# A change to a kernel

A Trainium2 kernel in raw Bass. Each change is traced through the code before it is run; then its result is given, and at the end why.

## The inputs

From the reference program:

~~~python
kernel_name = 'mk_conv_seq_d2_conv_nchw64_r4_cb755f'
~~~

The reference program's inputs, by name, type and shape:

~~~text
x: float32 [32, 16, 56, 56]
L0_conv_beta: float32 [16]
L1_conv_w_off: float32 [27, 16, 3, 3]
L1_conv_b_off: float32 [27]
L1_conv_w: float32 [16, 16, 3, 3]
L1_conv_b: float32 [16]
L1_conv_gamma: float32 [16]
L1_conv_beta: float32 [16]
~~~

## The kernel

This version passes the check below. Parts that the changes do not touch are left out, as marked.

~~~python
import concourse.bass as bass
from concourse import mybir
from contextlib import ExitStack
B, C, H, W = 32, 16, 56, 56
O = 16
KK = 9
HW = H * W
M_ALL = B * HW
GROUPS = 4
GB = B // GROUPS
PADW = W + 2
PADHW = (H + 2) * PADW
PAIRS = B // 2
UNIT_ROWS = 4
UNITS = H // UNIT_ROWS
N_UNITS = PAIRS * UNITS
UPX = UNIT_ROWS * W
WIN = 8
N_WIN = 15
BASE_WIN = 7
STAGE_ROWS = UNIT_ROWS + 2 + WIN - 1
TOP = 64
NEAR = 2 * WIN
XT_ROWS = TOP + H + TOP
XT_ROW = XT_ROWS * C
PLANE = B * KK * HW
DENSE = PLANE // 128
DCH = 392
D_RING = 3
D_IT = DENSE // DCH // D_RING
NT = 10
KINDS = 6
TAPS_PX = KK * W
KIND = {}
KIND = {}
KIND = {}
KIND = {}
KIND = {}
KIND = {}
KIND = {}
KIND = {}
KIND = {}
KIND = {}
def program(nc, dr):
    fp32, f32r, i32 = mybir.dt.float32, mybir.dt.float32r, mybir.dt.int32
    ALU, ACT, AX = mybir.AluOpType, mybir.ActivationFunctionType, mybir.AxisListType
    def dram(name, offset, dims):
        return bass.AP(tensor=dr[name].tensor, offset=offset, ap=dims)
    def sub(tile, part, parts, offset, dims):
        pitch = tile[:].ap[0][0]
        return bass.AP(tensor=tile[:].tensor, offset=part * pitch + offset, ap=[[pitch, parts]] + dims)
    def peel(eng, count, body):
        body(0, False)
        with eng.Fori(1, count - 1) as it:
            body(it, False)
        body(count - 1, True)
    def wait(eng, sem, value):
        if not (isinstance(value, int) and value <= 0):
            eng.wait_ge(sem, value)
    outer = ExitStack()
    with outer:
        def tools(stack):
            def sb(name, cols, dt=fp32, parts=128):
                return stack.enter_context(nc.sbuf_tensor(name, [parts, cols], dt))
            def ps(name, banks=1):
                return stack.enter_context(nc.psum_tensor(name, [128, 512 * banks], fp32))
            def sem(name):
                return stack.enter_context(nc.semaphore(name))
            return sb, ps, sem
        sb, ps, sem = tools(outer)
        X = sb("X", GROUPS * HW)
        XH = sb("XH", GROUPS * PADHW)
# ... lines 73 to 77 left out
        zeros = sb("zeros", XT_ROWS * C)
        with ExitStack() as st:
            sb, ps, sem = tools(st)
            CH = 448
            IT = GROUPS * HW // CH // 2
# ... lines 83 to 100 left out
            LOADS = ((ident, "ident"), (same_image, "same_image"), (same_channel, "same_channel"), (vecs, "vecs"),
# ... lines 102 to 104 left out
            def _(sp):
                for g in range(GROUPS):
                    sp.dma_start(X[:, g * HW:(g + 1) * HW],
                                 dram("x", g * 128 * HW, [[HW, 128], [1, HW]])).then_inc(x_loaded[g], 16)
            @block.gpsimd
            def _(pool):
                pool.memset(XH[:, :], 0.0).then_inc(zeroed, 1)
                pool.memset(zeros[:, :], 0.0).then_inc(zeroed, 1)
                pool.wait_ge(zeroed, 2)
# ... lines 114 to 189 left out
            def _(pe):
                pe.wait_ge(consts_loaded, 16 * len(LOADS))
                pe.wait_ge(dve_step, 2)
                nc.tensor.matmul(ps_a[:, 0:1], same_channel[:, :], small[:, 0:1],
                                 start=True, stop=True).then_inc(pe_step, 1)
                def gram(it, last, first):
                    for b in range(2):
                        c = 2 * it + b
                        pe.wait_ge(staged, c + 1)
                        wait(pe, evacuated, c - 1)
                        for i in range(4):
                            t = nc.tensor.transpose(ps_pix[b][0:112, i * 128:(i + 1) * 128],
# ... lines 202 to 210 left out
                pe.wait_ge(dve_step, 4)
                nc.tensor.matmul(ps_b[:, 0:128], same_channel[:, :], S1[:, :], start=True, stop=True).then_inc(pe_step, 1)
                pe.wait_ge(dve_step, 10)
                nc.tensor.matmul(ps_c[:, 0:1], same_image[:, :], small[:, 2:3], start=True, stop=True).then_inc(pe_step, 1)
                pe.wait_ge(dve_step, 12)
                def newton(i, last):
                    pe.wait_ge(new_p, i + 1)
                    nc.tensor.matmul(ps_a[:, 0:128], Pm[:, :], Pm[:, :], start=True, stop=True).then_inc(products, 1)
                    nc.tensor.matmul(ps_b[:, 0:128], Pm[:, :], SN[:, :], start=True, stop=True).then_inc(products, 1)
                    pe.wait_ge(pp_ready, i + 1)
                    pe.wait_ge(act_ready, 2 * i + 2)
                    nc.tensor.matmul(ps_c[:, 0:128], PP[:, :], PS[:, :], start=True, stop=True).then_inc(products, 1)
                peel(pe, NT, newton)
        with ExitStack() as st:
            sb, ps, sem = tools(st)
            ROWS = 8
            CH = ROWS * W
            IT = H // ROWS
            xst = [sb(f"xst{i}", CH + W) for i in range(2)]
            xts = [sb(f"xts{i}", GB * ROWS * C, parts=W) for i in range(2)]
            ps_w = [ps(f"ps_w{i}") for i in range(2)]
            ps_x = [ps(f"ps_x{i}", 2) for i in range(2)]
            padded = sem("padded")
            whitened, with_beta, kept, turned, sorted_, stored_pads, stored_xh = [
                sem(n) for n in ("whitened", "with_beta", "kept", "turned", "sorted", "stored_pads", "stored_xh")]
            stored_xt = [sem(f"stored_xt{i}") for i in range(2)]
            block = st.enter_context(nc.Block())
            @block.tensor
            def _(pe):
                pe.wait_ge(padded, 2)
                def lead(c, g, yb):
                    wait(pe, with_beta, c - 1)
                    nc.tensor.matmul(ps_w[g % 2][:, 0:CH], wm[:, :], sub(X, 0, 128, g * HW + yb * CH, [[1, CH]]),
                                     start=True, stop=True).then_inc(whitened, 1)
                def body(yb, last):
                    for g in range(GROUPS):
                        c = yb * GROUPS + g
                        lead(c, g, yb)
                        pe.wait_ge(with_beta, c + 1)
                        wait(pe, sorted_, c - 1)
                        for r in range(ROWS):
                            t = nc.tensor.transpose(ps_x[g % 2][0:2 * W, r * 128:(r + 1) * 128],
                                                    xst[g % 2][:, r * W:(r + 2) * W], ident[:, :])
                        t.then_inc(turned, 1)
                peel(pe, IT, body)
            @block.scalar
            def _(act):
                def body(yb, last):
                    for g in range(GROUPS):
                        c = yb * GROUPS + g
                        act.wait_ge(whitened, c + 1)
                        wait(act, turned, c - 1)
                        wait(act, kept, c - 1)
                        nc.scalar.activation(xst[g % 2][:, 0:CH], ps_w[g % 2][:, 0:CH], ACT.Identity,
                                             bias=vecs[:, 0:1]).then_inc(with_beta, 1)
                peel(act, IT, body)
            @block.gpsimd
            def _(pool):
                for i in range(2):
                    pool.memset(xst[i][:, CH:CH + W], 0.0).then_inc(padded, 1)
                def body(yb, last):
                    for g in range(GROUPS):
                        pool.wait_ge(with_beta, yb * GROUPS + g + 1)
                        pool.tensor_copy(sub(XH, 0, 128, g * PADHW + (yb * ROWS + 1) * PADW + 1, [[PADW, ROWS], [1, W]]),
                                         xst[g % 2][:, 0:CH].rearrange("p (r w) -> p r w", w=W)).then_inc(kept, 1)
                peel(pool, IT, body)
            @block.vector
            def _(dve):
                def body(yb, last):
                    for g in range(GROUPS):
                        c = yb * GROUPS + g
                        dve.wait_ge(turned, c + 1)
                        wait(dve, stored_xt[g % 2], 16 * (yb * 2 + g // 2))
                        for h in range(2):
                            e = nc.vector.tensor_copy(
                                sub(xts[g % 2], 0, W, h * 4 * C, [[ROWS * C, GB], [C, 4], [1, C]]),
                                sub(ps_x[g % 2], 0, W, h * 512, [[C, GB], [128, 4], [1, C]]))
                        e.then_inc(sorted_, 1)
                peel(dve, IT, body)
            @block.sync
            def _(sp):
                for first in (TOP - NEAR, TOP + H):
                    sp.dma_start(dram("xt", first * C, [[XT_ROW, W], [W * XT_ROW, B], [1, NEAR * C]]),
                                 sub(zeros, 0, W, 0, [[0, B], [1, NEAR * C]])).then_inc(stored_pads, 16)
                for row in (0, H + 1):
                    sp.dma_start(dram("xh", row * PADW, [[PADHW, 128], [128 * PADHW, GROUPS], [1, PADW]]),
                                 sub(XH, 0, 128, row * PADW, [[PADHW, GROUPS], [1, PADW]])).then_inc(stored_xh, 16)
                def body(yb, last):
                    for g in range(GROUPS):
                        sp.wait_ge(sorted_, yb * GROUPS + g + 1)
                        sp.dma_start(dram("xt", g * GB * W * XT_ROW + (TOP + yb * ROWS) * C,
                                          [[XT_ROW, W], [W * XT_ROW, GB], [1, ROWS * C]]),
                                     sub(xts[g % 2], 0, W, 0, [[ROWS * C, GB], [1, ROWS * C]])).then_inc(stored_xt[g % 2], 16)
                        sp.wait_ge(kept, yb * GROUPS + g + 1)
                        sp.dma_start(dram("xh", g * 128 * PADHW + (yb * ROWS + 1) * PADW, [[PADHW, 128], [1, ROWS * PADW]]),
                                     sub(XH, 0, 128, g * PADHW + (yb * ROWS + 1) * PADW, [[1, ROWS * PADW]])
                                     ).then_inc(stored_xh, 16)
                peel(sp, IT, body)
                sp.wait_ge(stored_xh, 16 * (IT * GROUPS + 2))
                sp.wait_ge(stored_pads, 32)
                for i in range(2):
                    sp.wait_ge(stored_xt[i], 16 * IT * 2)
        with ExitStack() as st:
            sb, ps, sem = tools(st)
            ROWS = 8
            CH = ROWS * W
            NCH = H // ROWS
            SHIFTS = 3 * 2 * C
# ... lines 319 to 328 left out
            def _(sp):
                sp.dma_start(woff[:, :], dram("woff", 0, [[3 * 96, SHIFTS], [1, 3 * 96]])).then_inc(w_loaded, 16)
                sp.dma_start(boff[:, :], dram("boff", 0, [[1, 96], [1, 1]])).then_inc(w_loaded, 16)
                def body(it, last):
                    for b in range(2):
                        pair = 2 * it + b
                        wait(sp, convolved, (pair - 1) * NCH)
                        for dy in range(3):
                            sp.dma_start(sub(x3[b], dy * 2 * C, 2 * C, 0, [[1, H * PADW]]),
                                         dram("xh", pair * 2 * C * PADHW + dy * PADW,
                                              [[PADHW, 2 * C], [1, H * PADW]])).then_inc(x3_loaded[b], 16)
                peel(sp, PAIRS // 2, body)
            @block.tensor
            def _(pe):
                pe.wait_ge(w_loaded, 32)
                def body(it, last):
                    for b in range(2):
                        pair = 2 * it + b
                        pe.wait_ge(x3_loaded[b], 48 * (it + 1))
                        for ch in range(NCH):
                            n = pair * NCH + ch
                            bank = (b * NCH + ch) % 2
                            wait(pe, biased, n - 1)
                            for kx in range(3):
                                m = nc.tensor.matmul(ps_o[bank][0:96, 0:CH], woff[:, kx * 96:(kx + 1) * 96],
                                                     sub(x3[b], 0, SHIFTS, ch * ROWS * PADW + kx, [[PADW, ROWS], [1, W]]),
                                                     start=(kx == 0), stop=(kx == 2))
                            m.then_inc(convolved, 1)
                peel(pe, PAIRS // 2, body)
# ... lines 358 to 376 left out
        with ExitStack() as st:
            sb, ps, sem = tools(st)
            RPC = DCH // W
# ... lines 380 to 392 left out
            def three(tile):
                return sub(tile, 0, 128, 0, [[DCH, 3], [1, DCH]])
# ... lines 395 to 405 left out
                def lead(it, b):
                    n = D_RING * it + b
                    wait(sp, low, n - D_RING + 1)
                    for tile, off, kind in ((logit[b], 0, 2), (px[b], 0, 1), (val[b], 2 * DCH, 0)):
                        sp.dma_start(sub(tile, 0, 128, off, [[1, DCH]]),
                                     dram("om", kind * PLANE + n * DCH, [[DENSE, 128], [1, DCH]])).then_inc(loaded[b], 16)
                    sp.dma_start(grid[b][:, :], dram("grid", n * DCH, [[DENSE, 128], [1, DCH]])).then_inc(loaded[b], 16)
# ... lines 413 to 423 left out
            def _(act):
                def lead(it, b):
                    n = D_RING * it + b
                    act.wait_ge(loaded[b], 64 * (it + 1))
                    nc.scalar.activation(sub(val[b], 0, 128, DCH, [[1, DCH]]), logit[b][:, :], ACT.Sigmoid).then_inc(masked, 1)
                def store(it, b):
                    n = D_RING * it + b
                    act.wait_ge(low, n + 1)
                    act.dma_start(dram("parts", n * DCH, [[DENSE, 128], [PLANE, KINDS], [1, DCH]]),
                                  sub(parts[b], 0, 128, 0, [[DCH, KINDS], [1, DCH]]).bitcast(fp32)).then_inc(stored[b], 16)
                def tail(it, b):
                    n = D_RING * it + b
                    act.wait_ge(scaled, n + 1)
                    wait(act, stored[b], 16 * it)
                    nc.scalar.copy(part(b, 0), three(val[b])).then_inc(high, 1)
                    if b or not (isinstance(it, int) and it == 0):
                        store(it if b else it - 1, (b - 1) % D_RING)
                overlapped(act, lead, tail)
                store(D_IT - 1, D_RING - 1)
            @block.gpsimd
            def _(pool):
                def body(it, last):
                    for b in range(D_RING):
                        n = D_RING * it + b
                        pool.wait_ge(high, n + 1)
                        pool.tensor_tensor(part(b, 1), three(val[b]), part(b, 0).bitcast(fp32), ALU.subtract).then_inc(low, 1)
                peel(pool, D_IT, body)
            @block.vector
            def _(dve):
                def body(it, last):
                    for b in range(D_RING):
                        n = D_RING * it + b
                        dve.wait_ge(loaded[b], 64 * (it + 1))
                        nc.vector.tensor_tensor(px[b][:, :], px[b][:, :], grid[b][:, :], ALU.add).then_inc(summed, 1)
                        oy = sub(val[b], 0, 128, 2 * DCH, [[W, RPC], [1, W]])
                        nc.vector.tensor_reduce(sub(row_max, 0, 128, n * RPC, [[1, RPC]]), oy, axis=AX.X, op=ALU.max)
                        nc.vector.tensor_reduce(sub(row_min, 0, 128, n * RPC, [[1, RPC]]), oy, axis=AX.X,
                                                op=ALU.min).then_inc(ranged, 1)
                        dve.wait_ge(summed, n + 1)
                        dve.wait_ge(masked, n + 1)
                        nc.vector.tensor_tensor(sub(val[b], 0, 128, 0, [[1, DCH]]), sub(val[b], 0, 128, DCH, [[1, DCH]]),
                                                px[b][:, :], ALU.mult).then_inc(scaled, 1)
                peel(dve, D_IT, body)
        with ExitStack() as st:
            sb, ps, sem = tools(st)
            ROW = TAPS_PX
# ... lines 470 to 472 left out
            win_bias = sb("win_bias", N_WIN)
            conv_w = sb("conv_w", KK * 32)
            conv_b = sb("conv_b", 1)
            stage = [[sb(f"stage{b}{i}", STAGE_ROWS * C) for i in range(2)] for b in range(2)]
            rows = [sb(f"rows{b}", KK * UPX, f32r) for b in range(2)]
            plus = [sb(f"plus{b}", ROW) for b in range(2)]
            tent_x = [sb(f"tent_x{b}", ROW) for b in range(2)]
            dist_y = [sb(f"dist_y{b}", 2 * ROW) for b in range(2)]
            G = [sb(f"G{b}", 2 * UNIT_ROWS * ROW) for b in range(2)]
            res = [sb(f"res{b}", UPX // 2) for b in range(2)]
# ... lines 483 to 489 left out
                sem(n) for n in ("x_spread", "y_spread", "plus_ready", "tent_ready", "dist_ready", "dist_capped",
                                 "sampled", "weighted", "reduced", "res_ready")]
            res_stored = [sem(f"res_stored{b}") for b in range(2)]
            LOADS = ((sel32, "sel"), (win_bias, "win_bias"), (conv_w, "conv_w"), (conv_b, "conv_b"))
            IT = N_UNITS // 2
            block = st.enter_context(nc.Block())
            def place(eng, it, b):
                pair, u = it // (UNITS // 2), (it % (UNITS // 2)) * 2 + b
                return (pair, u) if isinstance(it, int) else (eng.snap(pair), eng.snap(u))
            def load_unit(eng, b, pair, u, win):
                for i in range(2):
                    eng.dma_start(sub(stage[b][i], 64 * i, W, 0, [[1, STAGE_ROWS * C]]),
                                  dram("xt", (pair * 2 + i) * W * XT_ROW + (TOP - 1 + u * UNIT_ROWS + WIN * win - 60) * C,
                                       [[XT_ROW, W], [1, STAGE_ROWS * C]])).then_inc(stage_loaded[b], 16)
            def load_rows(eng, b, pair, u):
                for i in range(2):
                    eng.dma_start(sub(rows[b], KINDS * i, KINDS, 0, [[UPX, KK], [1, UPX]]).bitcast(fp32),
                                  dram("parts", (pair * 2 + i) * KK * HW + u * UPX,
                                       [[PLANE, KINDS], [HW, KK], [1, UPX]])).then_inc(rows_loaded[b], 16)
            def conv_rows(b, pair, u):
                for j in range(4):
# ... lines 511 to 513 left out
            def taps(b, q):
                return sub(rows[b], 0, 128, q * W, [[UPX, KK], [1, W]])
            @block.sync
            def _(sp):
                sp.wait_ge(cleared, 6)
                def store(it, b):
                    where = place(sp, it, b)
                    sp.wait_ge(res_ready, 2 * it + b + 1)
                    for dst, src in conv_rows(b, *where):
                        sp.dma_start(dst, src).then_inc(res_stored[b], 16)
                def body(it, last):
                    for b in range(2):
                        n = 2 * it + b
                        pair, u = place(sp, it, b)
                        wait(sp, sampled, 2 * UNIT_ROWS * (n - 1))
                        load_unit(sp, b, pair, u, BASE_WIN)
                        wait(sp, y_spread, UNIT_ROWS * (n - 1))
                        load_rows(sp, b, pair, u)
                        if not (isinstance(it, int) and it == 0):
# ... lines 533 to 535 left out
                    store(IT - 1, b)
                for b in range(2):
                    sp.wait_ge(res_stored[b], 64 * IT)
            @block.gpsimd
            def _(pool):
                for b in range(2):
                    for i in range(2):
                        pool.memset(stage[b][i][:, :], 0.0).then_inc(cleared, 1)
                    pool.memset(rows[b][:, :].bitcast(fp32), 0.0).then_inc(cleared, 1)
            def stream(eng, lead, work, after=None):
                lead(0, 0, 0)
                def body(it, last):
                    for b in range(2):
                        for q in range(UNIT_ROWS):
                            wrap = q == UNIT_ROWS - 1
                            if not (last and b == 1 and wrap):
                                lead(it + (1 if wrap and b else 0), (1 - b) if wrap else b, (q + 1) % UNIT_ROWS)
                            work(it, b, q)
                            if after and q == 1 and not (isinstance(it, int) and it == 0 and b == 0):
                                after(it - 1 + b, 1 - b)
                peel(eng, IT, body)
                if after:
                    after(IT - 1, 1)
            @block.tensor
            def _(pe):
                pe.wait_ge(cast, 1)
                pe.wait_ge(consts_loaded, 16 * len(LOADS))
                def lead(it, b, q):
                    r = (2 * it + b) * UNIT_ROWS + q
                    if q == 0:
                        pe.wait_ge(rows_loaded[b], 32 * (it + 1))
                    wait(pe, plus_ready, r)
                    nc.tensor.matmul(ps_p[:, 0:ROW], sel_plus, taps(b, q), start=True, stop=True)
                    wait(pe, tent_ready, r)
                    nc.tensor.matmul(ps_m[:, 0:ROW], sel_minus, taps(b, q), start=True, stop=True).then_inc(x_spread, 1)
                    wait(pe, dist_ready, r)
                    for i in range(2):
                        m = nc.tensor.matmul(ps_y[:, i * 512:i * 512 + ROW], sel_y[i], taps(b, q), start=True, stop=True)
                    m.then_inc(y_spread, 1)
                def work(it, b, q):
                    r = (2 * it + b) * UNIT_ROWS + q
                    if q == 0:
                        pe.wait_ge(stage_loaded[b], 32 * (it + 1))
                    pe.wait_ge(tent_ready, r + 1)
                    for i in range(2):
                        wait(pe, weighted, 2 * r - 1 + i)
                        for ky in range(3):
                            m = nc.tensor.matmul(ps_v[:, i * 512 + ky * 3 * W:i * 512 + (ky + 1) * 3 * W],
                                                 stage[b][i][:, (q + ky) * C:(q + ky + WIN) * C],
                                                 tent_x[q % 2][:, ky * 3 * W:(ky + 1) * 3 * W],
                                                 start=True, stop=True)
                        m.then_inc(sampled, 1)
                def after(it, b):
                    n = 2 * it + b
                    pe.wait_ge(weighted, 2 * UNIT_ROWS * (n + 1))
                    wait(pe, res_ready, n - 1)
                    for k in range(KK):
                        for j in range(4):
                            i, h = j // 2, j % 2
                            m = nc.tensor.matmul(ps_r[b][32 * j:32 * j + 32, 0:UPX // 2], conv_w[:, k * 32:(k + 1) * 32],
                                                 sub(G[b], 0, 128, (i * UNIT_ROWS + 2 * h) * ROW + k * W, [[ROW, 2], [1, W]]),
                                                 start=(k == 0), stop=(k == KK - 1))
                    m.then_inc(reduced, 1)
                stream(pe, lead, work, after)
            @block.scalar
            def _(act):
                for tile, name in LOADS:
                    n = tile[:].shape[1]
                    act.dma_start(tile[:, :], dram(name, 0, [[n, 128], [1, n]])).then_inc(consts_loaded, 16)
                act.wait_ge(consts_loaded, 16 * len(LOADS))
                nc.scalar.copy(sel[:, :], sel32[:, :]).then_inc(cast, 1)
                def lead(it, b, q):
                    r = (2 * it + b) * UNIT_ROWS + q
                    act.wait_ge(x_spread, r + 1)
                    wait(act, tent_ready, r - 1)
                    nc.scalar.activation(plus[q % 2][:, :], ps_p[:, 0:ROW], ACT.Relu).then_inc(plus_ready, 1)
                    act.wait_ge(y_spread, r + 1)
                    wait(act, weighted, 2 * (r - 1))
                    nc.scalar.activation(sub(dist_y[q % 2], 0, 128, 0, [[ROW, 2], [1, ROW]]),
                                         sub(ps_y, 0, 128, 0, [[512, 2], [1, ROW]]), ACT.Abs,
                                         bias=win_bias[:, BASE_WIN:BASE_WIN + 1]).then_inc(dist_ready, 1)
                def after(it, b):
                    n = 2 * it + b
                    act.wait_ge(reduced, n + 1)
                    wait(act, res_stored[b], 64 * it)
                    nc.scalar.activation(res[b][:, :], ps_r[b][:, 0:UPX // 2], ACT.Identity, scale=-1.0,
                                         bias=conv_b[:, 0:1]).then_inc(res_ready, 1)
                stream(act, lead, lambda it, b, q: None, after)
            @block.vector
            def _(dve):
                def lead(it, b, q):
                    r = (2 * it + b) * UNIT_ROWS + q
                    dve.wait_ge(x_spread, r + 1)
                    dve.wait_ge(plus_ready, r + 1)
                    wait(dve, sampled, 2 * (r - 1))
                    nc.vector.scalar_tensor_tensor(tent_x[q % 2][:, :], ps_m[:, 0:ROW], 0.0, plus[q % 2][:, :],
                                                   ALU.max, ALU.min).then_inc(tent_ready, 1)
                def work(it, b, q):
                    r = (2 * it + b) * UNIT_ROWS + q
                    if q == 0:
                        wait(dve, reduced, 2 * it + b - 1)
                    dve.wait_ge(dist_ready, r + 1)
                    nc.vector.tensor_scalar(dist_y[q % 2][:, :], dist_y[q % 2][:, :], 1.0, 1.0,
                                            ALU.min, ALU.subtract).then_inc(dist_capped, 1)
                    dve.wait_ge(dist_capped, r + 1)
                    for i in range(2):
                        dve.wait_ge(sampled, 2 * r + 1 + i)
                        nc.vector.tensor_tensor(
                            sub(G[b], 0, 128, (i * UNIT_ROWS + q) * ROW, [[1, ROW]]),
                            sub(dist_y[q % 2], 0, 128, i * ROW, [[1, ROW]]),
                            sub(ps_v, 0, 128, i * 512, [[1, ROW]]), ALU.mult).then_inc(weighted, 1)
                stream(dve, lead, work)
        with ExitStack() as st:
            sb, ps, sem = tools(st)
            ROW = TAPS_PX
            TABLE = N_UNITS * N_WIN
            PU = UNITS * N_WIN
# ... lines 653 to 673 left out
            before, added_to = sb("before", UPX // 2), sb("added_to", UPX // 2)
# ... lines 675 to 678 left out
            S = {n: sem(n) for n in names}
            Q = {n: [sem(f"{n}_row{q}") for q in range(UNIT_ROWS)] for n in (
                "x_spreads", "x_plus_ready", "x_tent_ready", "x_dist_ready", "x_capped", "x_sampled", "x_weighted")}
            block = st.enter_context(nc.Block())
            def windows(eng, work):
                eng.wait_ge(S["x_tables"], 4)
                with eng.Fori(0, PAIRS) as pair:
                    some = eng.value_load(any_pair[0:1, bass.ds(pair, 1)], min_val=0, max_val=1)
# ... lines 687 to 740 left out
            def _(pool):
                for tile in (xstage[0][:, :], xstage[1][:, :], xrows[:, :].bitcast(fp32), before[:, :], added_to[:, :]):
                    pool.memset(tile, 0.0).then_inc(S["x_cleared"], 1)
# ... lines 744 to 797 left out
            def _(act):
                for tile, name in ((xsel32, "sel"), (xwin_bias, "win_bias"), (xconv_w, "conv_w")):
                    n = tile[:].shape[1]
                    act.dma_start(tile[:, :], dram(name, 0, [[n, 128], [1, n]])).then_inc(S["x_consts"], 16)
                act.wait_ge(S["x_consts"], 48)
                nc.scalar.copy(xsel[:, :], xsel32[:, :]).then_inc(S["x_cast"], 1)
                def work(turn, pair, u, win):
                    for q in range(UNIT_ROWS):
                        act.wait_ge(Q["x_spreads"][q], turn)
                        nc.scalar.activation(xplus[:, :], xps_p[:, 0:ROW], ACT.Relu).then_inc(Q["x_plus_ready"][q], 1)
                        nc.scalar.activation(sub(xdist, 0, 128, 0, [[ROW, 2], [1, ROW]]),
                                             sub(xps_y, 0, 128, 0, [[512, 2], [1, ROW]]), ACT.Abs,
                                             bias=sub(xwin_bias, 0, 128, win, [[1, 1]])).then_inc(Q["x_dist_ready"][q], 1)
                windows(act, work)
# ... lines 812 to 843 left out
        with ExitStack() as st:
            sb, ps, sem = tools(st)
            CH = 448
            NCH = GROUPS * HW // CH
            PER = HW // CH
# ... lines 849 to 859 left out
            def _(sp):
                for g in range(GROUPS):
                    sp.dma_start(X[:, g * HW:(g + 1) * HW],
                                 dram("conv", g * 128 * HW, [[HW, 128], [1, HW]])).then_inc(loaded[g], 16)
                for g in range(GROUPS):
                    sp.wait_ge(added, g + 1)
                    sp.dma_start(dram("out", g * 128 * HW, [[HW, 128], [1, HW]]), y[g % 2][:, :]).then_inc(out_stored[g % 2], 16)
                for i in range(2):
                    sp.wait_ge(out_stored[i], 32)
            @block.tensor
            def _(pe):
                pe.wait_ge(dve_step, 2)
                nc.tensor.matmul(ps_s[0][:, 0:1], same_channel[:, :], mv[:, 0:1], start=True, stop=True).then_inc(pe_step, 1)
                pe.wait_ge(dve_step, 5)
                nc.tensor.matmul(ps_s[1][:, 0:1], same_channel[:, :], t[:, 2:3], start=True, stop=True).then_inc(pe_step, 1)
            @block.scalar
            def _(act):
                act.wait_ge(dve_step, 6)
                nc.scalar.activation(t[:, 4:5], t[:, 3:4], ACT.Sqrt).then_inc(act_step, 1)
                act.wait_ge(dve_step, 12)
                for g in range(GROUPS):
                    wait(act, out_stored[g % 2], 16 * (g // 2))
                    nc.scalar.activation(y[g % 2][:, :], X[:, g * HW:(g + 1) * HW], ACT.Relu, scale=t[:, 8:9],
                                         bias=t[:, 10:11]).then_inc(activated, 1)
# ... lines 884 to 946 left out
def kernel(x, L0_conv_beta, L1_conv_w_off, L1_conv_b_off, L1_conv_w, L1_conv_b, L1_conv_gamma, L1_conv_beta):
# ... lines 948 to 954 left out
    tile = lambda v: np.tile(np.asarray(v), GB)
# ... lines 956 to 962 left out
        for kind in range(3):
# ... lines 964 to 973 left out
    nc = bacc.Bacc("TRN2", target_bir_lowering=False, num_devices=1)
    fp32 = mybir.dt.float32
    dr = {n: nc.dram_tensor(f"in_{n}", a.shape, fp32, kind="ExternalInput").ap() for n, a in arrays.items()}
    for name, size, dt in (("xt", B * W * XT_ROW, fp32), ("xh", B * C * PADHW, fp32), ("om", 3 * PLANE, fp32),
                           ("parts", KINDS * PLANE, fp32), ("row_max", PLANE // W, fp32), ("row_min", PLANE // W, fp32),
                           ("conv", B * O * HW, fp32), ("needed", 2 * N_UNITS * N_WIN, fp32)):
        dr[name] = nc.dram_tensor(f"scratch_{name}", (size,), dt, kind=KIND.get(name, "Internal")).ap()
    dr["out"] = nc.dram_tensor("out", (B, O, H, W), fp32, kind="ExternalOutput").ap()
    program(nc, dr)
    r = run_bass_kernel_spmd(nc, [{f"in_{n}": a for n, a in arrays.items()}], core_ids=[0])
    return r.results[0]["out"]
~~~

## The check

Each version is built for the chip and then run in the instruction-level simulator with its race detector on. The run must end, and the outputs must be finite and agree with the reference within bounds. A version can fail by a data race, a semaphore race, a deadlock, NaN or inf, wrong values, a read of memory that it has not written, or a refusal by the build. The simulator fills memory that was never written with NaN and refuses most reads of bytes that still belong to an earlier tile.

## Change 1, to the kernel above

~~~diff
--- before.py
+++ after.py
@@ -31,16 +31,6 @@
 NT = 10
 KINDS = 6
 TAPS_PX = KK * W
-KIND = {}
-KIND = {}
-KIND = {}
-KIND = {}
-KIND = {}
-KIND = {}
-KIND = {}
-KIND = {}
-KIND = {}
-KIND = {}
 def program(nc, dr):
     fp32, f32r, i32 = mybir.dt.float32, mybir.dt.float32r, mybir.dt.int32
     ALU, ACT, AX = mybir.AluOpType, mybir.ActivationFunctionType, mybir.AxisListType
@@ -228,13 +218,19 @@
             IT = H // ROWS
             xst = [sb(f"xst{i}", CH + W) for i in range(2)]
             xts = [sb(f"xts{i}", GB * ROWS * C, parts=W) for i in range(2)]
+            xts_hi = [sb(f"xts_hi{i}", GB // 2 * ROWS * C, f32r, parts=W) for i in range(2)]
+            xts_lo = [sb(f"xts_lo{i}", GB // 2 * ROWS * C, f32r, parts=W) for i in range(2)]
             ps_w = [ps(f"ps_w{i}") for i in range(2)]
             ps_x = [ps(f"ps_x{i}", 2) for i in range(2)]
-            padded = sem("padded")
+            padded, rounded = sem("padded"), sem("rounded")
             whitened, with_beta, kept, turned, sorted_, stored_pads, stored_xh = [
                 sem(n) for n in ("whitened", "with_beta", "kept", "turned", "sorted", "stored_pads", "stored_xh")]
             stored_xt = [sem(f"stored_xt{i}") for i in range(2)]
             block = st.enter_context(nc.Block())
+            def even(tile, h):
+                return sub(tile, 0, W, h * 4 * C, [[ROWS * C, GB // 2], [C, 4], [1, C]])
+            def even_ps(b, h):
+                return sub(ps_x[b], 0, W, h * 512, [[2 * C, GB // 2], [128, 4], [1, C]])
             @block.tensor
             def _(pe):
                 pe.wait_ge(padded, 2)
@@ -263,6 +259,11 @@
                         wait(act, kept, c - 1)
                         nc.scalar.activation(xst[g % 2][:, 0:CH], ps_w[g % 2][:, 0:CH], ACT.Identity,
                                              bias=vecs[:, 0:1]).then_inc(with_beta, 1)
+                        act.wait_ge(turned, c + 1)
+                        wait(act, stored_xt[g % 2], 48 * (yb * 2 + g // 2))
+                        for h in range(2):
+                            e = nc.scalar.copy(even(xts_hi[g % 2], h), even_ps(g % 2, h))
+                        e.then_inc(rounded, 1)
                 peel(act, IT, body)
             @block.gpsimd
             def _(pool):
@@ -280,11 +281,15 @@
                     for g in range(GROUPS):
                         c = yb * GROUPS + g
                         dve.wait_ge(turned, c + 1)
-                        wait(dve, stored_xt[g % 2], 16 * (yb * 2 + g // 2))
+                        wait(dve, stored_xt[g % 2], 48 * (yb * 2 + g // 2))
                         for h in range(2):
                             e = nc.vector.tensor_copy(
                                 sub(xts[g % 2], 0, W, h * 4 * C, [[ROWS * C, GB], [C, 4], [1, C]]),
                                 sub(ps_x[g % 2], 0, W, h * 512, [[C, GB], [128, 4], [1, C]]))
+                        dve.wait_ge(rounded, c + 1)
+                        for h in range(2):
+                            e = nc.vector.tensor_tensor(even(xts_lo[g % 2], h), even_ps(g % 2, h),
+                                                        even(xts_hi[g % 2], h).bitcast(fp32), ALU.subtract)
                         e.then_inc(sorted_, 1)
                 peel(dve, IT, body)
             @block.sync
@@ -292,6 +297,10 @@
                 for first in (TOP - NEAR, TOP + H):
                     sp.dma_start(dram("xt", first * C, [[XT_ROW, W], [W * XT_ROW, B], [1, NEAR * C]]),
                                  sub(zeros, 0, W, 0, [[0, B], [1, NEAR * C]])).then_inc(stored_pads, 16)
+                for first in (TOP - WIN, TOP + H):
+                    for name in ("xt_hi", "xt_lo"):
+                        sp.dma_start(dram(name, first * C, [[XT_ROW, W], [W * XT_ROW, PAIRS], [1, WIN * C]]),
+                                     sub(zeros, 0, W, 0, [[0, PAIRS], [1, WIN * C]])).then_inc(stored_pads, 16)
                 for row in (0, H + 1):
                     sp.dma_start(dram("xh", row * PADW, [[PADHW, 128], [128 * PADHW, GROUPS], [1, PADW]]),
                                  sub(XH, 0, 128, row * PADW, [[PADHW, GROUPS], [1, PADW]])).then_inc(stored_xh, 16)
@@ -301,15 +310,20 @@
                         sp.dma_start(dram("xt", g * GB * W * XT_ROW + (TOP + yb * ROWS) * C,
                                           [[XT_ROW, W], [W * XT_ROW, GB], [1, ROWS * C]]),
                                      sub(xts[g % 2], 0, W, 0, [[ROWS * C, GB], [1, ROWS * C]])).then_inc(stored_xt[g % 2], 16)
+                        for name, tile in (("xt_hi", xts_hi[g % 2]), ("xt_lo", xts_lo[g % 2])):
+                            sp.dma_start(dram(name, g * GB // 2 * W * XT_ROW + (TOP + yb * ROWS) * C,
+                                              [[XT_ROW, W], [W * XT_ROW, GB // 2], [1, ROWS * C]]),
+                                         sub(tile, 0, W, 0, [[ROWS * C, GB // 2], [1, ROWS * C]]).bitcast(fp32)
+                                         ).then_inc(stored_xt[g % 2], 16)
                         sp.wait_ge(kept, yb * GROUPS + g + 1)
                         sp.dma_start(dram("xh", g * 128 * PADHW + (yb * ROWS + 1) * PADW, [[PADHW, 128], [1, ROWS * PADW]]),
                                      sub(XH, 0, 128, g * PADHW + (yb * ROWS + 1) * PADW, [[1, ROWS * PADW]])
                                      ).then_inc(stored_xh, 16)
                 peel(sp, IT, body)
                 sp.wait_ge(stored_xh, 16 * (IT * GROUPS + 2))
-                sp.wait_ge(stored_pads, 32)
+                sp.wait_ge(stored_pads, 96)
                 for i in range(2):
-                    sp.wait_ge(stored_xt[i], 16 * IT * 2)
+                    sp.wait_ge(stored_xt[i], 48 * IT * 2)
         with ExitStack() as st:
             sb, ps, sem = tools(st)
             ROWS = 8
@@ -473,10 +487,14 @@
             win_bias = sb("win_bias", N_WIN)
             conv_w = sb("conv_w", KK * 32)
             conv_b = sb("conv_b", 1)
-            stage = [[sb(f"stage{b}{i}", STAGE_ROWS * C) for i in range(2)] for b in range(2)]
+            stage = [sb(f"stage{b}", STAGE_ROWS * C) for b in range(2)]
+            stage_hi = [sb(f"stage_hi{b}", STAGE_ROWS * C, f32r) for b in range(2)]
+            stage_lo = [sb(f"stage_lo{b}", STAGE_ROWS * C, f32r) for b in range(2)]
             rows = [sb(f"rows{b}", KK * UPX, f32r) for b in range(2)]
             plus = [sb(f"plus{b}", ROW) for b in range(2)]
-            tent_x = [sb(f"tent_x{b}", ROW) for b in range(2)]
+            tent_x = [sb(f"tent_x{q}", ROW) for q in range(UNIT_ROWS)]
+            tent_a = [sb(f"tent_a{q}", ROW, f32r) for q in range(UNIT_ROWS)]
+            tent_rest = [sb(f"tent_rest{b}", ROW, parts=64) for b in range(2)]
             dist_y = [sb(f"dist_y{b}", 2 * ROW) for b in range(2)]
             G = [sb(f"G{b}", 2 * UNIT_ROWS * ROW) for b in range(2)]
             res = [sb(f"res{b}", UPX // 2) for b in range(2)]
@@ -490,17 +508,24 @@
                 sem(n) for n in ("x_spread", "y_spread", "plus_ready", "tent_ready", "dist_ready", "dist_capped",
                                  "sampled", "weighted", "reduced", "res_ready")]
             res_stored = [sem(f"res_stored{b}") for b in range(2)]
+            tent_rounded, rest_ready, rest_moved = sem("tent_rounded"), sem("rest_ready"), sem("rest_moved")
+            LOADS_PER_UNIT = 5
             LOADS = ((sel32, "sel"), (win_bias, "win_bias"), (conv_w, "conv_w"), (conv_b, "conv_b"))
             IT = N_UNITS // 2
             block = st.enter_context(nc.Block())
             def place(eng, it, b):
                 pair, u = it // (UNITS // 2), (it % (UNITS // 2)) * 2 + b
                 return (pair, u) if isinstance(it, int) else (eng.snap(pair), eng.snap(u))
-            def load_unit(eng, b, pair, u, win):
-                for i in range(2):
-                    eng.dma_start(sub(stage[b][i], 64 * i, W, 0, [[1, STAGE_ROWS * C]]),
-                                  dram("xt", (pair * 2 + i) * W * XT_ROW + (TOP - 1 + u * UNIT_ROWS + WIN * win - 60) * C,
-                                       [[XT_ROW, W], [1, STAGE_ROWS * C]])).then_inc(stage_loaded[b], 16)
+            def load_unit(eng, b, pair, u):
+                row = (TOP - 1 + u * UNIT_ROWS + WIN * BASE_WIN - 60) * C
+                eng.dma_start(sub(stage[b], 64, W, 0, [[1, STAGE_ROWS * C]]),
+                              dram("xt", (pair * 2 + 1) * W * XT_ROW + row,
+                                   [[XT_ROW, W], [1, STAGE_ROWS * C]])).then_inc(stage_loaded[b], 16)
+                for tile, name in ((stage_hi[b], "xt_hi"), (stage_lo[b], "xt_lo")):
+                    for half in range(2):
+                        eng.dma_start(sub(tile, 64 * half, W, 0, [[1, STAGE_ROWS * C]]).bitcast(fp32),
+                                      dram(name, pair * W * XT_ROW + row,
+                                           [[XT_ROW, W], [1, STAGE_ROWS * C]])).then_inc(stage_loaded[b], 16)
             def load_rows(eng, b, pair, u):
                 for i in range(2):
                     eng.dma_start(sub(rows[b], KINDS * i, KINDS, 0, [[UPX, KK], [1, UPX]]).bitcast(fp32),
@@ -515,7 +540,7 @@
                 return sub(rows[b], 0, 128, q * W, [[UPX, KK], [1, W]])
             @block.sync
             def _(sp):
-                sp.wait_ge(cleared, 6)
+                sp.wait_ge(cleared, 8)
                 def store(it, b):
                     where = place(sp, it, b)
                     sp.wait_ge(res_ready, 2 * it + b + 1)
@@ -526,7 +551,7 @@
                         n = 2 * it + b
                         pair, u = place(sp, it, b)
                         wait(sp, sampled, 2 * UNIT_ROWS * (n - 1))
-                        load_unit(sp, b, pair, u, BASE_WIN)
+                        load_unit(sp, b, pair, u)
                         wait(sp, y_spread, UNIT_ROWS * (n - 1))
                         load_rows(sp, b, pair, u)
                         if not (isinstance(it, int) and it == 0):
@@ -536,31 +561,43 @@
                     store(IT - 1, b)
                 for b in range(2):
                     sp.wait_ge(res_stored[b], 64 * IT)
-            @block.gpsimd
-            def _(pool):
-                for b in range(2):
-                    for i in range(2):
-                        pool.memset(stage[b][i][:, :], 0.0).then_inc(cleared, 1)
-                    pool.memset(rows[b][:, :].bitcast(fp32), 0.0).then_inc(cleared, 1)
-            def stream(eng, lead, work, after=None):
-                lead(0, 0, 0)
+            def stream(eng, ops, after=None):
+                def run(it, b, q, last):
+                    for ahead, op in ops:
+                        row = b * UNIT_ROWS + q + ahead
+                        later, row = row // (2 * UNIT_ROWS), row % (2 * UNIT_ROWS)
+                        if not (last and later) and not (it is None and not later):
+                            op(0 if it is None else it + later if later else it, row // UNIT_ROWS, row % UNIT_ROWS)
+                first = max(ahead for ahead, op in ops)
+                for q in range(UNIT_ROWS - first, UNIT_ROWS):
+                    run(None, 1, q, False)
                 def body(it, last):
                     for b in range(2):
                         for q in range(UNIT_ROWS):
-                            wrap = q == UNIT_ROWS - 1
-                            if not (last and b == 1 and wrap):
-                                lead(it + (1 if wrap and b else 0), (1 - b) if wrap else b, (q + 1) % UNIT_ROWS)
-                            work(it, b, q)
+                            run(it, b, q, last)
                             if after and q == 1 and not (isinstance(it, int) and it == 0 and b == 0):
                                 after(it - 1 + b, 1 - b)
                 peel(eng, IT, body)
                 if after:
                     after(IT - 1, 1)
+            @block.gpsimd
+            def _(pool):
+                for b in range(2):
+                    for tile in (stage[b][:, :], stage_hi[b][:, :].bitcast(fp32), stage_lo[b][:, :].bitcast(fp32),
+                                 rows[b][:, :].bitcast(fp32)):
+                        pool.memset(tile, 0.0).then_inc(cleared, 1)
+                def rest(it, b, q):
+                    r = (2 * it + b) * UNIT_ROWS + q
+                    pool.wait_ge(tent_rounded, r + 1)
+                    wait(pool, rest_moved, r - 1)
+                    pool.tensor_tensor(tent_rest[q % 2][:, :], tent_x[q][0:64, :], tent_a[q][0:64, :].bitcast(fp32),
+                                       ALU.subtract).then_inc(rest_ready, 1)
+                stream(pool, [(2, rest)])
             @block.tensor
             def _(pe):
                 pe.wait_ge(cast, 1)
                 pe.wait_ge(consts_loaded, 16 * len(LOADS))
-                def lead(it, b, q):
+                def spread_x(it, b, q):
                     r = (2 * it + b) * UNIT_ROWS + q
                     if q == 0:
                         pe.wait_ge(rows_loaded[b], 32 * (it + 1))
@@ -568,23 +605,30 @@
                     nc.tensor.matmul(ps_p[:, 0:ROW], sel_plus, taps(b, q), start=True, stop=True)
                     wait(pe, tent_ready, r)
                     nc.tensor.matmul(ps_m[:, 0:ROW], sel_minus, taps(b, q), start=True, stop=True).then_inc(x_spread, 1)
+                def spread_y(it, b, q):
+                    r = (2 * it + b) * UNIT_ROWS + q
                     wait(pe, dist_ready, r)
                     for i in range(2):
                         m = nc.tensor.matmul(ps_y[:, i * 512:i * 512 + ROW], sel_y[i], taps(b, q), start=True, stop=True)
                     m.then_inc(y_spread, 1)
-                def work(it, b, q):
+                def columns(it, b, q):
                     r = (2 * it + b) * UNIT_ROWS + q
                     if q == 0:
-                        pe.wait_ge(stage_loaded[b], 32 * (it + 1))
+                        pe.wait_ge(stage_loaded[b], 16 * LOADS_PER_UNIT * (it + 1))
+                    def three(i, passes):
+                        for ky in range(3):
+                            for n, (image, tent) in enumerate(passes):
+                                m = nc.tensor.matmul(ps_v[:, i * 512 + ky * 3 * W:i * 512 + (ky + 1) * 3 * W],
+                                                     image[:, (q + ky) * C:(q + ky + WIN) * C],
+                                                     tent[:, ky * 3 * W:(ky + 1) * 3 * W],
+                                                     start=(n == 0), stop=(n == len(passes) - 1))
+                        m.then_inc(sampled, 1)
                     pe.wait_ge(tent_ready, r + 1)
-                    for i in range(2):
-                        wait(pe, weighted, 2 * r - 1 + i)
-                        for ky in range(3):
-                            m = nc.tensor.matmul(ps_v[:, i * 512 + ky * 3 * W:i * 512 + (ky + 1) * 3 * W],
-                                                 stage[b][i][:, (q + ky) * C:(q + ky + WIN) * C],
-                                                 tent_x[q % 2][:, ky * 3 * W:(ky + 1) * 3 * W],
-                                                 start=True, stop=True)
-                        m.then_inc(sampled, 1)
+                    wait(pe, weighted, 2 * r - 1)
+                    three(1, [(stage[b], tent_x[q])])
+                    pe.wait_ge(rest_moved, r + 1)
+                    wait(pe, weighted, 2 * r)
+                    three(0, [(stage_hi[b], tent_a[q]), (stage_lo[b], tent_a[q])])
                 def after(it, b):
                     n = 2 * it + b
                     pe.wait_ge(weighted, 2 * UNIT_ROWS * (n + 1))
@@ -596,7 +640,7 @@
                                                  sub(G[b], 0, 128, (i * UNIT_ROWS + 2 * h) * ROW + k * W, [[ROW, 2], [1, W]]),
                                                  start=(k == 0), stop=(k == KK - 1))
                     m.then_inc(reduced, 1)
-                stream(pe, lead, work, after)
+                stream(pe, [(2, spread_x), (1, spread_y), (0, columns)], after)
             @block.scalar
             def _(act):
                 for tile, name in LOADS:
@@ -604,33 +648,45 @@
                     act.dma_start(tile[:, :], dram(name, 0, [[n, 128], [1, n]])).then_inc(consts_loaded, 16)
                 act.wait_ge(consts_loaded, 16 * len(LOADS))
                 nc.scalar.copy(sel[:, :], sel32[:, :]).then_inc(cast, 1)
-                def lead(it, b, q):
+                def relu(it, b, q):
                     r = (2 * it + b) * UNIT_ROWS + q
                     act.wait_ge(x_spread, r + 1)
                     wait(act, tent_ready, r - 1)
                     nc.scalar.activation(plus[q % 2][:, :], ps_p[:, 0:ROW], ACT.Relu).then_inc(plus_ready, 1)
+                def distance(it, b, q):
+                    r = (2 * it + b) * UNIT_ROWS + q
                     act.wait_ge(y_spread, r + 1)
                     wait(act, weighted, 2 * (r - 1))
                     nc.scalar.activation(sub(dist_y[q % 2], 0, 128, 0, [[ROW, 2], [1, ROW]]),
                                          sub(ps_y, 0, 128, 0, [[512, 2], [1, ROW]]), ACT.Abs,
                                          bias=win_bias[:, BASE_WIN:BASE_WIN + 1]).then_inc(dist_ready, 1)
+                def rounding(it, b, q):
+                    r = (2 * it + b) * UNIT_ROWS + q
+                    act.wait_ge(tent_ready, r + 1)
+                    wait(act, sampled, 2 * (r - 3))
+                    nc.scalar.copy(tent_a[q][0:64, :], tent_x[q][0:64, :]).then_inc(tent_rounded, 1)
                 def after(it, b):
                     n = 2 * it + b
                     act.wait_ge(reduced, n + 1)
                     wait(act, res_stored[b], 64 * it)
                     nc.scalar.activation(res[b][:, :], ps_r[b][:, 0:UPX // 2], ACT.Identity, scale=-1.0,
                                          bias=conv_b[:, 0:1]).then_inc(res_ready, 1)
-                stream(act, lead, lambda it, b, q: None, after)
+                stream(act, [(2, relu), (1, distance), (2, rounding)], after)
             @block.vector
             def _(dve):
-                def lead(it, b, q):
+                def tent(it, b, q):
                     r = (2 * it + b) * UNIT_ROWS + q
                     dve.wait_ge(x_spread, r + 1)
                     dve.wait_ge(plus_ready, r + 1)
-                    wait(dve, sampled, 2 * (r - 1))
-                    nc.vector.scalar_tensor_tensor(tent_x[q % 2][:, :], ps_m[:, 0:ROW], 0.0, plus[q % 2][:, :],
+                    wait(dve, sampled, 2 * (r - 3))
+                    nc.vector.scalar_tensor_tensor(tent_x[q][:, :], ps_m[:, 0:ROW], 0.0, plus[q % 2][:, :],
                                                    ALU.max, ALU.min).then_inc(tent_ready, 1)
-                def work(it, b, q):
+                def move(it, b, q):
+                    r = (2 * it + b) * UNIT_ROWS + q
+                    dve.wait_ge(rest_ready, r + 1)
+                    wait(dve, sampled, 2 * (r - 3))
+                    nc.vector.tensor_copy(tent_a[q][64:128, :], tent_rest[q % 2][:, :]).then_inc(rest_moved, 1)
+                def weight(it, b, q):
                     r = (2 * it + b) * UNIT_ROWS + q
                     if q == 0:
                         wait(dve, reduced, 2 * it + b - 1)
@@ -638,13 +694,13 @@
                     nc.vector.tensor_scalar(dist_y[q % 2][:, :], dist_y[q % 2][:, :], 1.0, 1.0,
                                             ALU.min, ALU.subtract).then_inc(dist_capped, 1)
                     dve.wait_ge(dist_capped, r + 1)
-                    for i in range(2):
-                        dve.wait_ge(sampled, 2 * r + 1 + i)
+                    for n, i in enumerate((1, 0)):
+                        dve.wait_ge(sampled, 2 * r + 1 + n)
                         nc.vector.tensor_tensor(
                             sub(G[b], 0, 128, (i * UNIT_ROWS + q) * ROW, [[1, ROW]]),
                             sub(dist_y[q % 2], 0, 128, i * ROW, [[1, ROW]]),
                             sub(ps_v, 0, 128, i * 512, [[1, ROW]]), ALU.mult).then_inc(weighted, 1)
-                stream(dve, lead, work)
+                stream(dve, [(2, tent), (1, move), (0, weight)])
         with ExitStack() as st:
             sb, ps, sem = tools(st)
             ROW = TAPS_PX
@@ -974,10 +1030,11 @@
     nc = bacc.Bacc("TRN2", target_bir_lowering=False, num_devices=1)
     fp32 = mybir.dt.float32
     dr = {n: nc.dram_tensor(f"in_{n}", a.shape, fp32, kind="ExternalInput").ap() for n, a in arrays.items()}
-    for name, size, dt in (("xt", B * W * XT_ROW, fp32), ("xh", B * C * PADHW, fp32), ("om", 3 * PLANE, fp32),
+    for name, size, dt in (("xt", B * W * XT_ROW, fp32), ("xt_hi", PAIRS * W * XT_ROW, fp32),
+                           ("xt_lo", PAIRS * W * XT_ROW, fp32), ("xh", B * C * PADHW, fp32), ("om", 3 * PLANE, fp32),
                            ("parts", KINDS * PLANE, fp32), ("row_max", PLANE // W, fp32), ("row_min", PLANE // W, fp32),
                            ("conv", B * O * HW, fp32), ("needed", 2 * N_UNITS * N_WIN, fp32)):
-        dr[name] = nc.dram_tensor(f"scratch_{name}", (size,), dt, kind=KIND.get(name, "Internal")).ap()
+        dr[name] = nc.dram_tensor(f"scratch_{name}", (size,), dt, kind="Internal").ap()
     dr["out"] = nc.dram_tensor("out", (B, O, H, W), fp32, kind="ExternalOutput").ap()
     program(nc, dr)
     r = run_bass_kernel_spmd(nc, [{f"in_{n}": a for n, a in arrays.items()}], core_ids=[0])
~~~

### Trace

1. The hunks in order.
 - The `KIND = {}` lines go, and scratch tensors become `kind="Internal"`.
 - Whitening block: new `xts_hi`/`xts_lo` (f32r, 56 partitions, 512 columns), semaphore `rounded`, and views `even` and `even_ps`.
 - There ACT copies even images from `ps_x`, DVE subtracts, and SP stores three tensors per chunk on `stored_xt`. Counts go 16→48 and 32→96.
 - Sampling block: `stage` becomes one fp32 tile per b plus `stage_hi` and `stage_lo`. `tent_x` gets 4 slots; `tent_a` (4) and `tent_rest` (2) are new.
 - `load_unit` makes 5 DMAs, and `cleared` goes 6→8.
 - `stream` takes (ahead, op) pairs. Pool gains `rest`, ACT `rounding`, DVE `move`. The PE order over images becomes 1, then 0.
 - DRAM gains `xt_hi` and `xt_lo`.

2. `KIND`. An empty dictionary's `get(name, "Internal")` gives "Internal" for every name, so the replacement is equal.

3. Even-image geometry. `ps_x` holds 128 columns per row r, namely 8 images of 16 channels. `even_ps` steps 2*C=32 over 4 images, 128 over 4 rows, 1 over 16, so h=0 ends at 96+384+15=495, inside its bank. `even` writes k*128+h*64+r*16+c, at most 511 of 512, and both h cover every column. The DRAM base `g * GB // 2` is g*4, and four images from there make pairs 4g..4g+3. The last, 15, fits `PAIRS * W * XT_ROW`.

4. Can a whitening slot be overwritten early? At c=0 the stored wait is 0 and is skipped. At g=2, yb=0 slot 0 was used once, 3 DMAs of 16 = 48, and the wait is 48*(0+1)=48. At yb=6, g=3 it is 48*13=624, thirteen earlier uses. SP issues those stores after `sorted_`, which comes from the last DVE subtract, so the earlier read of `xts_hi` has ended too. No DMA of the new use can count early, because it needs this chunk's `sorted_`. The final wait is 48*14=672; pads are 6*16=96.

5. Does whitening lock up? For chunk c ACT writes `xst`, then waits `turned` c+1. PE's `lead(c)` precedes its transposes, which need only `with_beta` c+1 and `sorted_` c-1. DVE waits `rounded` c+1 only after its own copy. PE may reuse `ps_x` for c+2 after `sorted_` c+1, which includes ACT's reads, since DVE waited on `rounded`. The cycle is open.

6. Do ACT and DVE touch one bank together? Both start on `turned` c+1: ACT's `nc.scalar.copy(even(...), even_ps(g % 2, h))` and DVE's `tensor_copy` read the same two banks on partitions 0–55, and nothing printed orders them. For c=0 no storage wait spaces them either. The bytes have no writer then, so the values cannot depend on order. The Trainium skill's PSUM page, however, says a ScalarE read with a VectorE read on one bank and quadrant raises a collision on silicon. The memory race is closed by both being reads and by PE's `sorted_` wait. The bank overlap stays open: whether the detector counts read against read is not settled by any printed line.

7. Operands. The DVE subtract has one PSUM input and one SBUF input, both from partition 0, which is legal. Pool's `rest` touches only SBUF. `move` reads partitions 0–63 and writes 64–127 through dim 0, legal as separate starts. The f32r tiles are written as f32r by ACT or DVE, or as already rounded words by DMA, except for memset zeros. Each f32r matmul has 128 stationary and 168 moving columns.

8. Are all rows of `xt_hi` written before being read? Row base is TOP-1+4u+56-60=TOP-5+4u. For u=0 the read is TOP-5..TOP+7; for u=13, TOP+47..TOP+59. Pads cover TOP-8..TOP-1 and TOP+56..TOP+63; the body covers TOP..TOP+55. Partitions 56–63 and 120–127 of the stage tiles, and 0–63 of `stage`, come from memsets; SP waits `cleared` 8 = 4 tiles × 2.

9. `stream`, by hand. First = 2. Prologue q=2 gives row 8, so ahead-2 runs row 0. At q=3 ahead-2 runs row 1 and ahead-1 runs row 0; current-row ops are skipped. In body step s the ops run s+2, s+1 and s. At b=1, q=2, ahead 2 the row wraps to it+1, b=0, q=0. In the last trip the `last and later` test drops rows beyond the end, so no count is left over.

10. Deadlock at step s. PE x(s+2) needs relu and tent of s+1, from the step before. ACT relu(s+2) needs x(s+2) and tent(s). DVE tent(s+2) needs those and columns(s-2). ACT distance(s+1) needs y(s+1) and weight(s-1). Rounding(s+2) needs tent(s+2), which DVE reaches before weight(s). Pool rest(s+2) needs move(s). Columns(s) needs move(s), from DVE's step s-1, and that needs rest(s) and rounding(s) from step s-2. At the start, x0, relu0, tent0, rounding0, rest0 and move0 come in this order. ACT `after` for unit n-1 at unit n, q=1 waits on PE's `after` in the same step, which needs weighted 8n, already supplied. No cycle appears.

11. Slot reuse. Tent row r replaces r-4 and waits sampled 2(r-3), the end of columns(r-4). Those waited `rest_moved`, which follows Pool's and ACT's reads. `tent_a` has the same guard on both writers. `tent_rest` has two slots; rest(r) waits `rest_moved` r-1, thus row r-2. `plus` and `dist_y` keep two slots with guards r-1 and 2(r-1).

12. PSUM order in sampling. `three(1, ...)` waits weighted 2r-1, the first weight of row r-1, now image 1. `three(0, ...)` waits 2r, image 0. DVE uses sampled 2r+1 for i=1 and 2r+2 for i=0. Each bank's ky groups use disjoint columns and finish before the next begins, so each `start` harms no open sum.

13. Loads. Unit n waits sampled 8(n-1), so unit n-2 in its slot is finished. PE waits 80*(it+1), the sum of 5 DMAs, with the next five not yet issued. `load_rows` waits y_spread 4(n-1), and PE issued that unit's x spreads earlier. SP's left-out lines around `store` are not guessed at.

14. Values. Image 0 is hi·(a+rest)+lo·(a+rest): both halves of the stage tiles hold the same image, and `tent_a` holds a below and rest above. Image 1 uses fp32 `stage` with zeros in the lower half. Both products match up to rounding.

15. Space in sampling, per partition: outer X 50176, XH 53824, zeros 11776 = 115776. Local: stages 4992, rows 16128, plus 4032, tent_x 8064, tent_a 8064, tent_rest 4032, dist 8064, G 32256, res 896, conv_w 1152, biases 64 = 87744. That is 203520 of about 212,800, before the left-out constants and `sel` tiles, whose sizes cannot be totalled; nothing printed crosses the limit.

16. Weighing. Counts, slots, geometry and ordering close. The riskiest access is the parallel ACT and DVE read of `ps_x`: its data hazard closes at `dve.wait_ge(rounded, c + 1)` with PE's `sorted_` wait, while the bank overlap could still be reported. Space comes second. The forecast is a pass, with a bank-conflict report as the main alternative.

Verdict before the run: it passes the check (chance of passing: 62 in 100).

### Result

The version failed with a data race.

~~~text
PsumBankConflict: PSUM bank conflict (core 0): Activation READ(ps_x0) and the earlier DVE READ(ps_x0) both use PSUM bank 2, partitions 0-31, and nothing orders them: the earlier instruction is DVE instruction #73 and engine Activation is only synchronized with DVE instructions through #72.
Prior Instruction I-767 : DVE TensorCopy wait:S[turned]>=1 out=[dt.float32@xts0_set:[[1024, 56], [128, 8], [1, 64]]] in=[dt.float32@ps_x0_set:[[1024, 56], [16, 8], [128, 4], [1, 16]]] 
Current Instruction I-575 : ACT TensorCopy wait:S[turned]>=1 out=[dt.float32r@xts_hi0_set:[[512, 56], [128, 4], [1, 64]]] in=[dt.float32@ps_x0_set:[[1024, 56], [32, 4], [128, 4], [1, 16]]] 
~~~

## Trying a fix

Step 6 already found this fault. ACT's I-575, the copy into xts_hi0, and DVE's I-767, the `tensor_copy` into xts0, both start on turned>=1 and read ps_x0 in bank 2. ACT is synchronized only through #72, while the read is #73. Waiting on `rounded` before DVE's first read must order them.

~~~diff
--- before.py
+++ after.py
@@ -283,9 +283,9 @@
                         dve.wait_ge(turned, c + 1)
                         wait(dve, stored_xt[g % 2], 48 * (yb * 2 + g // 2))
+                        dve.wait_ge(rounded, c + 1)
                         for h in range(2):
                             e = nc.vector.tensor_copy(
                                 sub(xts[g % 2], 0, W, h * 4 * C, [[ROWS * C, GB], [C, 4], [1, C]]),
                                 sub(ps_x[g % 2], 0, W, h * 512, [[C, GB], [128, 4], [1, C]]))
-                        dve.wait_ge(rounded, c + 1)
                         for h in range(2):
                             e = nc.vector.tensor_tensor(even(xts_lo[g % 2], h), even_ps(g % 2, h),
~~~

ACT's two reads of chunk c now finish before either DVE read. ACT's next read of that slot waits `turned` c+3, behind PE's `sorted_` c+1, so the reverse order closes too. ACT needs nothing from DVE in chunk c, hence no cycle, and no count changes. The build reached simulation, so space fits. The remaining risk is a fault in the sampling block, including its left-out PSUM declarations, that this early stop hid. Chance of passing: 85 in 100.

The patched version passed the check.

The run confirms that with DVE's `rounded` wait ahead of its first `ps_x` read the whole program passes, sampling block included; the patched version was not run on a chip. The patch cures the fault and keeps every part of the change. It gives up overlap between the ACT and DVE copies, even where one could read the h=0 bank while the other reads the h=1 bank.

## Why change 1 failed

The rule is on the Trainium skill's page for PSUM: two engines may not use one bank in the same 32-partition quadrant at once, reads against reads included.

In the kernel before the change only DVE read `ps_x`; `turned` and `sorted_` kept PE and DVE apart. That page measures a ScalarE read with a VectorE read as raising the collision, with mostly wrong data, so on a chip overlapping reads could raise the error and return wrong values.

The trace in hindsight. Step 6 found the exact pair and cited the skill page, then left it open: "whether the detector counts read against read is not settled by any printed line". Step 16 then weighed it as only an alternative to a pass.

The cited page counts reads against reads among the collisions and reports wrong data from colliding readers. That decides the case for a chip without knowing the detector, since no semaphore orders the two copies of a chunk.

Step 6's "The bytes have no writer then, so the values cannot depend on order" therefore does not hold for a chip on which the reads overlap.

Step 7's 168 moving columns hold only for the products in `columns`: the spreads over `taps`, whose `rows` tiles are f32r too, move 504. The failure does not turn on this.

The possible space fault of step 15 is not a fault: the failing version was built with those sampling tiles and reached the run, and the patched version passed with them.

To carry over. When a change gives a PSUM tile a second reading engine, check that a semaphore orders the two reads for each bank and quadrant that both engines read; a shared wait on the producer does not, and two reads still conflict.
